# A change to a kernel

A Trainium2 kernel in raw Bass. Each change is traced through the code before it is run; then its result is given, and at the end why.

## The inputs

The reference program's inputs, by name, type and shape:

~~~text
x: float32 [32, 128, 128]
ctx_1024: float32 [32, 128, 128]
L0_xattn_Wq: float32 [128, 128]
L0_xattn_Wk: float32 [128, 128]
L0_xattn_Wv: float32 [128, 128]
L0_xattn_gru_wih: float32 [384, 128]
L0_xattn_gru_whh: float32 [384, 128]
L0_xattn_gru_bih: float32 [384]
L0_xattn_gru_bhh: float32 [384]
L0_xattn_slot_norm_w: float32 [128]
L0_xattn_input_norm_w: float32 [128]
L0_ffn_Wg: float32 [128, 8]
L0_ffn_W1: float32 [8, 128, 512]
L0_ffn_b1: float32 [8, 512]
L0_ffn_W2: float32 [8, 512, 128]
L0_ffn_b2: float32 [8, 128]
~~~

## The kernel

This version passes the check below. Parts that the changes do not touch are left out, as marked.

~~~python
from contextlib import ExitStack
import concourse.bass as bass
from concourse import mybir
F32 = mybir.dt.float32
F32R = mybir.dt.float32r
BF16 = mybir.dt.bfloat16
U32 = mybir.dt.uint32
I32 = mybir.dt.int32
ALU = mybir.AluOpType
ACT = mybir.ActivationFunctionType
AX = mybir.AxisListType
P = 128
def xattn_moe_kernel(nc, x, ctx, proj, gru, columns, Wg, W1, b1, W2, b2, out):
    B, S, D = x.shape
    E, _, F = W1.shape
    TOP = 2
    T = B * S
    CAP = 2 * TOP * T // E
    NTOK = T // P
    GB = 4
    NG = B // GB
    LANES = 4
    ROUNDS = NG // LANES
    ITERS = 3
    GW = GB * S
    FC = F // P
    TILES = TOP * T // P + E - 1
    NJ = TILES + TILES % 2
    SCALE = float(D) ** -0.5
    LOG_P = P.bit_length() - 1
    INVALID = 16384.0
    ln_dram = nc.dram_tensor("ln_rows", [T, D], F32, kind="Internal").ap()
    y_dram = nc.dram_tensor("expert_rows", [TOP * T, D], F32, kind="Internal").ap()
    bias_dram = nc.dram_tensor("bias_parts", [3, E * D], BF16, kind="Internal").ap()
# ... lines 35 to 37 left out
    with ExitStack() as stack:
        def sb(name, shape, dt=F32):
            return stack.enter_context(nc.sbuf_tensor(name, shape, dt))
        def psum(name):
            return stack.enter_context(nc.psum_tensor(name, [P, 512], F32))
        def sem(name):
            return stack.enter_context(nc.semaphore(name))
        def lane_sems(name):
            return [sem(f"{name}{l}") for l in range(LANES)]
# ... lines 47 to 49 left out
        before = sb("before", [P, P], BF16)
        neg_half = sb("neg_half", [P, GB])
        proj_in = sb("proj_in", [P, 3, D])
        gru_in = sb("gru_in", [P, 2, 3, D])
        col_in = sb("col_in", [P, 8])
        wkq = sb("wkq", [P, D])
        wvT = sb("wvT", [P, D])
        gru_hi = sb("gru_hi", [P, 2, 3, D], F32R)
        gru_lo = sb("gru_lo", [P, 2, 3, D], F32R)
        WIH, WHH = 0, 1
        bias_rz = sb("bias_rz", [P, 2])
        bias_hn = sb("bias_hn", [P, 1])
        slot_scale = sb("slot_scale", [P, 1])
# ... lines 63 to 75 left out
        prob = [sb(f"prob{l}", [P, GB, S]) for l in range(LANES)]
        tr = [sb(f"tr{l}", [P, GB, S]) for l in range(LANES)]
        tz = [sb(f"tz{l}", [P, GB, S]) for l in range(LANES)]
        hn = [sb(f"hn{l}", [P, GB, S]) for l in range(LANES)]
        kq = [sb(f"kq{l}", [P, GB, P]) for l in range(LANES)]
        v = [sb(f"v{l}", [P, GB, D + 1]) for l in range(LANES)]
        rms = [sb(f"rms{l}", [P, GB]) for l in range(LANES)]
        peak = [sb(f"peak{l}", [P, GB]) for l in range(LANES)]
        uT, h_hi, h_lo, u_hi, u_lo = (
            [sb(f"{name}{l}", [P, GB, S], dt) for l in range(2)] * 2
            for name, dt in (("uT", F32), ("h_hi", F32R), ("h_lo", F32R), ("u_hi", F32R), ("u_lo", F32R)))
        zsum = [sb(f"zsum{l}", [P, GB]) for l in range(LANES)]
        zinv = [sb(f"zinv{l}", [P, GB]) for l in range(LANES)]
# ... lines 89 to 99 left out
        NP = TOP * NTOK
# ... lines 101 to 105 left out
        restart = sb("restart", [P, E, NTOK])
        at = sb("at", [P, TOP, NTOK])
        mask = sb("mask", [P, TOP, E, NTOK], BF16)
        either = sb("either", [P, E, NTOK], BF16)
# ... lines 110 to 141 left out
        exp2 = sb("exp2", [P, NTOK])
        gate = [sb(f"gate{c}", [P, NTOK]) for c in range(TOP)]
        gsum = sb("gsum", [P, NTOK])
        denom = sb("denom", [P, NTOK])
        RB = 4
        from_col = [sb(f"from_col{b}", [P, 1], U32) for b in range(RB)]
        to_col = [sb(f"to_col{b}", [P, 1], U32) for b in range(RB)]
        rows = [sb(f"rows{b}", [P, D]) for b in range(RB)]
        results = [sb(f"results{b}", [P, D]) for b in range(RB)]
        rowsT = [sb(f"rowsT{b}", [P, P]) for b in range(2)]
        hiddenT = tz[0:2]
        lane_bank = [psum(f"lane_bank{l}") for l in range(LANES)]
        bank_rz, bank_last, bank_hn, bank_xn = (psum(f"bank_{n}") for n in ("rz", "last", "hn", "xn"))
        bank_rows = lane_bank[2:4]
        bank_out = lane_bank[0:2]
        bank_hid = [bank_rz, bank_last]
        s_ident, s_const = sem("ident_set"), sem("const_set")
        s_wload, s_gload, s_wmoe, s_bload = sem("w_loaded"), sem("gru_w_loaded"), sem("moe_w_loaded"), sem("bias_loaded")
        s_wp, s_we = sem("w_product"), sem("w_evacuated")
        s_bcol = sem("bias_columns")
        s_bpart, s_bstore, s_brow, s_bzero = (sem("bias_part"), sem("bias_parts_stored"),
                                             sem("bias_rows_loaded"), sem("bias_rows_zeroed"))
        s_iota, s_iotaf = sem("iotas"), sem("iotas_float")
        s_route, s_mask, s_count = sem("routing_step"), sem("mask"), sem("counts")
        s_hott, s_hot, s_hotv, s_far, s_intile, s_hotrow, s_hotuse, s_table, s_texp = (
            sem(n) for n in ("tile_one_hots", "tile_values", "row_values", "row_distances", "row_in_tile", "row_one_hots", "one_hots_used", "table", "tile_expert"))
        s_shift, s_gexp = sem("logits_shifted"), sem("gate_exps")
        s_gate = sem("gates_step")
# ... lines 170 to 189 left out
        s_pk, s_sub, s_exp, s_zs, s_zi, s_at = (
            sem(n) for n in ("peak", "scores_shifted", "exp", "exp_sum", "exp_inverse", "attn"))
        s_ase, s_ai, s_u, s_un, s_uT, s_uTe = (
            sem(n) for n in ("attn_sum_copied", "attn_inverse", "update_product",
                                   "update_normed", "update_turned", "update_copied"))
        s_R, s_HN, s_Z, s_XN, s_tr, s_hn, s_tz = (
            sem(n) for n in ("r_product", "hn_product", "z_product", "xn_product", "r_tanh", "hn_copied",
                                   "z_tanh"))
        s_hhi, s_hlo, s_ulo = sem("h_high_part"), sem("h_low_part"), sem("update_low_part")
        s_rh, s_npre, s_n, s_hmn, s_zh = (
            sem(n) for n in ("r_times_hn", "n_sum", "n_tanh", "h_minus_n", "z_times"))
# ... lines 201 to 204 left out
        def nth(l, n):
            return LANES * n + l + 1
        def wait_h(eng, l, n):
            if n % ITERS == 0:
                eng.wait_ge(s_h0, nth(l, n // ITERS))
            else:
                eng.wait_ge(s_h, nth(l, n - 1))
        ITER = ["score", "attend", "gates", "update"]
        CYCLE = len(ITER) * ITERS + 1
        LEAD_IN = 3
        SLOTS = LEAD_IN + CYCLE * ROUNDS + LANES
        def slots_of(r):
            start = LEAD_IN + CYCLE * r
            last = r == ROUNDS - 1
            yield "measure", 0, start - (7 if r else 3)
            yield "square", 0, start - 3
            yield "context", 0, start - (3 if r else 2)
            yield "norm", 0, start - 2
            yield "project", 0, start - (2 if r else 1)
            yield "begin", 0, start - (1 if r else 2)
            for i in range(ITERS):
                for k, stage in enumerate(ITER):
                    yield stage, ITERS * r + i, start + len(ITER) * i + k
            yield "finish", 0, start + CYCLE - 1
            yield "weigh", 0, start + CYCLE - 1 + (0 if last else 2)
            yield "route", 0, start + CYCLE - 1 + (1 if last else 7)
            yield "choose", 0, start + CYCLE - 1 + (1 if last else 8)
        plan = {}
        for l in range(LANES):
            for r in range(ROUNDS):
                for stage, n, at_ in slots_of(r):
                    assert (l + at_, stage) not in plan
                    plan[l + at_, stage] = (l, r, n)
        def at_slot(slot):
            return {stage: lrn for (t, stage), lrn in plan.items() if t == slot}
        def num(q, w):
            return q * RB + w
        def turn_of(q, w):
            return q + w // RB
        def wait_pos(eng, s, value):
            if not isinstance(value, int) or value > 0:
                eng.wait_ge(s, value)
        LEAD = 4
        def run_tiles(eng, step):
            last_q = (TILES - 1 - LEAD) // RB
            def plain(j):
                step(j // RB, j % RB, lambda k: 0 <= j + k < TILES)
            for j in range(RB):
                plain(j)
            with eng.Fori(1, last_q) as q:
                for w in range(RB):
                    step(q, w, lambda k: True)
            for j in range(RB * last_q, TILES + 1):
                plain(j)
        def group(t, g):
            return t[:, GB * g:GB * g + GB, :]
        def product_of(l, b):
            at = (D + 1) * (b % 3)
            return (lane_bank[l] if b < 3 else bank_last)[:, at:at + D + 1]
        block = stack.enter_context(nc.Block())
        @block.sync
        def _(sp):
            sp.dma_start(proj_in[:, :, :], proj).then_inc(s_wload, 16)
            sp.dma_start(col_in[:, :], columns).then_inc(s_wload, 16)
            sp.dma_start(group(x2, 0), x_g[0]).then_inc(s_xload[0], 16)
            sp.dma_start(c_in[0][:, :, :], ctx_g[0]).then_inc(s_cload[0], 16)
            sp.dma_start(gru_in[:, :, :, :], gru).then_inc(s_gload, 16)
            for l in range(1, LANES):
                sp.dma_start(group(x2, l), x_g[l]).then_inc(s_xload[l], 16)
                sp.dma_start(c_in[l][:, :, :], ctx_g[l]).then_inc(s_cload[l], 16)
            sp.dma_start(wg_sb[:, :], Wg).then_inc(s_wmoe, 16)
            sp.dma_start(w1_sb[:, :, 0:F], W1.rearrange("e d f -> d e f")).then_inc(s_wmoe, 16)
            sp.dma_start(w1_sb[:, :, F:], b1).then_inc(s_wmoe, 16)
            sp.dma_start(w2_sb[:, :, :, :], W2.rearrange("e (c p) d -> p e c d", p=P)).then_inc(s_wmoe, 16)
            sp.dma_start(b_in[:, :], b2.rearrange("e (q n) -> (e q) n", q=P // E)).then_inc(s_bload, 16)
            sp.wait_ge(s_bpart, 5)
            for k in range(3):
                sp.dma_start(bias_dram[k, :].rearrange("(p n) -> p n", p=P), b_parts[:, k, :]).then_inc(s_bstore, 16)
            sp.wait_ge(s_bstore, 48)
            sp.wait_ge(s_bzero, 1)
            sp.dma_start(b_rows[0:3, :], bias_dram).then_inc(s_brow, 16)
            for slot in range(SLOTS):
                now = at_slot(slot)
                if "route" in now:
                    l, r, _ = now["route"]
                    sp.wait_ge(s_fln, nth(l, r))
                    sp.dma_start(ln_g[LANES * r + l], work[l][:, :, :]).then_inc(s_fst_[l], 16)
                if "begin" in now:
                    l, r, _ = now["begin"]
                    if r + 1 < ROUNDS:
                        g = LANES * (r + 1) + l
                        sp.wait_ge(s_cn, nth(l, r))
                        sp.dma_start(c_in[l][:, :, :], ctx_g[g]).then_inc(s_cload[l], 16)
                        sp.wait_ge(s_xst, nth(l, r))
                        sp.dma_start(group(x2, g), x_g[g]).then_inc(s_xload[l], 16)
            for b in range(RB):
                sp.wait_ge(s_back[b], 16 * len(range(b, TILES, RB)))
            y_c = y_dram.rearrange("(c k b s) d -> c k s b d", c=TOP, b=GB, s=P)
            out_g = out.rearrange("(g b) s d -> g s b d", b=GB)
            def load_results(k):
                if k >= LANES:
                    sp.wait_ge(s_both, k - LANES + 1)
                sp.dma_start(v[k % LANES][:, :, 0:D], y_c[0, k]).then_inc(s_yload[k % LANES], 16)
                sp.dma_start(c_in[k % LANES][:, :, :], y_c[1, k]).then_inc(s_yload[k % LANES], 16)
            for k in range(LANES):
                load_results(k)
            for k in range(NG):
                sp.wait_ge(s_both, k + 1)
                sp.dma_start(out_g[k], group(x2, k)).then_inc(s_out, 16)
                if k + LANES < NG:
                    load_results(k + LANES)
            sp.wait_ge(s_out, 16 * NG)
        @block.tensor
        def _(pe):
            pe.wait_ge(s_wload, 32)
            pe.matmul(bank_rz[:, 0:P], proj_in[:, 0, :], proj_in[:, 1, :], start=True, stop=True).then_inc(s_wp, 1)
            pe.wait_ge(s_ident, 2)
            def turn(bank, src):
                for b in range(GB):
                    last = pe.transpose(bank[:, b * P:(b + 1) * P], src[:, b, :], ident[:, :])
                return last
            def gate_product(bank, side, gate, hi, lo, start, stop):
                pe.matmul(bank[:, :], gru_hi[:, side, gate, :], hi[:, :, :],
                          start=start, stop=False)
                pe.matmul(bank[:, :], gru_lo[:, side, gate, :], hi[:, :, :],
                          start=False, stop=False)
                return pe.matmul(bank[:, :], gru_hi[:, side, gate, :], lo[:, :, :],
                                 start=False, stop=stop)
            def turn_context(l, r):
                pe.wait_ge(s_cn, nth(l, r))
                if r:
                    pe.wait_ge(s_uTe, nth(l, ITERS * r - 1))
                turn(lane_bank[l], work[l]).then_inc(s_cT, 1)
            def turn_x(l, r):
                pe.wait_ge(s_xn_, nth(l, r))
                if r:
                    pe.wait_ge(s_x2, nth(l, r - 1))
                    turn(lane_bank[l], work[l]).then_inc(s_xT, 1)
                else:
                    if l:
                        pe.wait_ge(s_h0, l)
                    turn(bank_hn, uT[l]).then_inc(s_xT, 1)
            def project_kq(l, r, _):
                pe.wait_ge(s_cTe, nth(l, r))
                pe.wait_ge(s_we, 3)
                pe.matmul(lane_bank[l][:, :], wkq[:, :], prob[l][:, :, :], start=True, stop=True)\
                    .then_inc(s_kq, 1)
            for slot in range(SLOTS):
                now = at_slot(slot)
                score, attend, gates = now.get("score"), now.get("attend"), now.get("gates")
                context, project, begin = now.get("context"), now.get("project"), now.get("begin")
                finish, route = now.get("finish"), now.get("route")
                if finish:
                    l, r, _ = finish
                    pe.wait_ge(s_h, nth(l, ITERS * r + ITERS - 1))
                    if r + 1 < ROUNDS:
                        pe.wait_ge(s_ve, nth(l, r + 1))
                    turn(lane_bank[l], hT[l]).then_inc(s_hf, 1)
                if project and not project[1]:
                    project_kq(*project)
                if gates:
                    l, _, n = gates
                    if l or n:
                        pe.wait_ge(s_tz, nth(l, n) - 1)
                    if n == 0:
                        pe.wait_ge(s_we, 6)
                        pe.wait_ge(s_h0, LANES)
                    pe.wait_ge(s_hlo, nth(l, n))
                    gate_product(bank_rz, WHH, 0, h_hi[l], h_lo[l], start=True, stop=False)
                if score:
                    l, _, n = score
                    pe.wait_ge(s_sq, nth(l, n))
                    for b in range(GB):
                        last = pe.matmul(lane_bank[l][:, b:b + 1], work[l][:, b, :], ones_col[:, :],
                                         start=True, stop=True)
                    last.then_inc(s_ssq, 1)
                if begin and not begin[1]:
                    turn_x(*begin[0:2])
                if context and not context[1]:
                    turn_context(*context[0:2])
                if gates:
                    l, _, n = gates
                    pe.wait_ge(s_ulo, nth(l, n))
                    gate_product(bank_rz, WIH, 0, u_hi[l], u_lo[l], start=False, stop=True)\
                        .then_inc(s_R, 1)
                if project and project[1]:
                    project_kq(*project)
                if score:
                    l, _, n = score
                    pe.wait_ge(s_ms, nth(l, n))
                    for b in range(GB):
                        last = pe.matmul(lane_bank[l][:, b * P:(b + 1) * P], hT[l][:, b, :], kq[l][:, b, :],
                                         start=True, stop=True)
                    last.then_inc(s_sc, 1)
                if attend:
                    l, _, n = attend
                    pe.wait_ge(s_at, nth(l, n))
                    if l or n:
                        pe.wait_ge(s_un, nth(l, n) - 1)
                    for b in range(GB):
                        last = pe.matmul(product_of(l, b), prob[l][:, b, :], v[l][:, b, :], start=True, stop=True)
                    last.then_inc(s_u, 1)
                if gates:
                    l, _, n = gates
                    if l or n:
                        pe.wait_ge(s_hn, nth(l, n) - 1)
                    gate_product(bank_hn, WHH, 2, h_hi[l], h_lo[l], start=True, stop=True)\
                        .then_inc(s_HN, 1)
                if route:
                    l, r, _ = route
                    pe.wait_ge(s_fln, nth(l, r))
                    turn(lane_bank[l], work[l]).then_inc(s_fT, 1)
                if context and context[1]:
                    turn_context(*context[0:2])
                if project:
                    l, r, _ = project
                    pe.wait_ge(s_kqe, nth(l, r))
                    for b in range(GB):
                        last = pe.matmul(lane_bank[l][:, b * D:(b + 1) * D], prob[l][:, b, :], wvT[:, :],
                                         start=True, stop=True)
                    last.then_inc(s_v, 1)
                if begin and begin[1]:
                    turn_x(*begin[0:2])
                if score:
                    l, _, n = score
                    pe.wait_ge(s_scs, nth(l, n))
                    turn(lane_bank[l], work[l]).then_inc(s_scT, 1)
                if gates:
                    l, _, n = gates
                    pe.wait_ge(s_tr, nth(l, n))
                    gate_product(bank_rz, WHH, 1, h_hi[l], h_lo[l], start=True, stop=False)
                if attend:
                    l, _, n = attend
                    pe.wait_ge(s_un, nth(l, n))
                    turn(lane_bank[l], work[l]).then_inc(s_uT, 1)
                if gates:
                    l, _, n = gates
                    gate_product(bank_rz, WIH, 1, u_hi[l], u_lo[l], start=False, stop=True)\
                        .then_inc(s_Z, 1)
                if route:
                    l, r, _ = route
                    pe.wait_ge(s_fTe, nth(l, r))
                    pe.wait_ge(s_wmoe, 64)
                    for b in range(GB):
                        last = pe.matmul(lane_bank[l][:, b * E:(b + 1) * E], prob[l][:, b, :], wg_sb[:, :],
                                         start=True, stop=True)
                    last.then_inc(s_lg, 1)
                if gates:
                    l, _, n = gates
                    if l or n:
                        pe.wait_ge(s_npre, nth(l, n) - 1)
                    gate_product(bank_xn, WIH, 2, u_hi[l], u_lo[l], start=True, stop=True)\
                        .then_inc(s_XN, 1)
            pe.wait_ge(s_const, 2)
            pe.wait_ge(s_mask, 3)
            for counted, bank in ((either, bank_hid[0]), (mask[:, 0], bank_xn)):
                pe.matmul(bank[:, 0:E * NTOK], before[:, :], counted[:, :, :], start=True, stop=True)
                pe.matmul(bank[:, E * NTOK:2 * E * NTOK], ones_bf[:, :], counted[:, :, :],
                          start=True, stop=True).then_inc(s_count, 1)
            table = bank_hn[:, 0:2 * NJ]
            pe.wait_ge(s_iotaf, 5)
            pe.matmul(table, zero_bf[:, 0:P], zero_bf[:, :], start=True, stop=False).then_inc(s_hotuse, 2)
            with pe.Fori(0, NP // 16) as q:
                for b in range(2):
# ... lines 469 to 471 left out
                    for i in range(8):
                        last = pe.matmul(table, hot_row[b][:, i, :], hot_value[b][:, i, :],
                                         start=False, stop=False)
                    last.then_inc(s_hotuse, 1)
            pe.matmul(table, zero_bf[:, 0:P], zero_bf[:, :], start=False, stop=True).then_inc(s_table, 1)
            pe.wait_ge(s_brow, 16)
            pe.wait_ge(s_texp, 1)
            def turn_rows(q, w):
                pe.wait_ge(s_rows[w % RB], 16 * (turn_of(q, w) + 1))
                wait_pos(pe, s_xe, num(q, w) - 1)
                pe.transpose(bank_rows[w % 2][:, 0:P], rows[w % RB][:, :], ident[:, :]).then_inc(s_xp, 1)
            def first_layer(q, w):
                pe.wait_ge(s_w1, num(q, w) + 1)
                pe.wait_ge(s_xe, num(q, w) + 1)
                wait_pos(pe, s_ge, num(q, w) - 1)
                for c in range(FC):
                    last = pe.matmul(bank_hid[w % 2][:, c * P:(c + 1) * P], w1_now[w % 2][:, c * P:(c + 1) * P],
                                     rowsT[w % 2][:, :], start=True, stop=True)
                last.then_inc(s_hp, 1)
            def second_layer(q, w):
                e = pe.value_load(tile_expert[0:1, bass.ds(num(q, w), 1)], min_val=0, max_val=E - 1)
                pe.wait_ge(s_ge, num(q, w) + 1)
                wait_pos(pe, s_ye, num(q, w) - 1)
                pe.matmul(bank_out[w % 2][:, 0:D], ones_bf[:, :], b_rows[:, bass.ds(e * D, D)],
                          start=True, stop=False)
                for c in range(FC):
                    last = pe.matmul(bank_out[w % 2][:, 0:D], hiddenT[w % 2][:, c, :],
                                     w2_flat[:, bass.ds(e * F + c * D, D)], start=False, stop=(c == FC - 1))
                last.then_inc(s_yp, 1)
            turn_rows(0, 0)
            turn_rows(0, 1)
            first_layer(0, 0)
            def pe_step(q, w, has):
                if has(1):
                    first_layer(q, w + 1)
                if has(2):
                    turn_rows(q, w + 2)
                if has(0):
                    second_layer(q, w)
            run_tiles(pe, pe_step)
        @block.scalar
        def _(act):
            def copy_context(l, r):
                act.wait_ge(s_cT, nth(l, r))
                act.activation(prob[l][:, :, :], lane_bank[l][:, :], ACT.Copy).then_inc(s_cTe, 1)
            def copy_x(l, r):
                act.wait_ge(s_xT, nth(l, r))
                act.activation(hT[l][:, :, :], (lane_bank[l] if r else bank_hn)[:, :], ACT.Copy).then_inc(s_h0, 1)
            def copy_kq(l, r, _):
                act.wait_ge(s_kq, nth(l, r))
                act.wait_ge(s_bcol, 3)
                act.activation(kq[l][:, :, :], lane_bank[l][:, :], ACT.Copy, scale=slot_scale[:, :])\
                    .then_inc(s_kqe, 1)
            for slot in range(SLOTS):
                now = at_slot(slot)
                score, attend, gates, update = (now.get(k) for k in ITER)
                context, project, begin = now.get("context"), now.get("project"), now.get("begin")
                square, route = now.get("square"), now.get("route")
                if score:
                    l, r, n = score
                    wait_h(act, l, n)
                    if r and n == ITERS * r + 2:
                        act.wait_ge(s_fst_[l], 16 * r)
                    act.activation(work[l][:, :, :], hT[l][:, :, :], ACT.Square).then_inc(s_sq, 1)
                if attend:
                    l, _, n = attend
                    wait_h(act, l, n)
                    if nth(l, n) > 2:
                        act.wait_ge(s_Z, nth(l, n) - 2)
                    act.activation(h_hi[l][:, :, :], hT[l][:, :, :], ACT.Copy).then_inc(s_hhi, 1)
                if square:
                    l, r, _ = square
                    act.wait_ge(s_cload[l], 16 * (r + 1))
                    for b in range(GB):
                        last = act.activation(prob[l][:, b, :], c_in[l][:, b, :], ACT.Square,
                                              accum_out=csum[l][:, b:b + 1])
                    last.then_inc(s_csq, 1)
                if project and not project[1]:
                    copy_kq(*project)
                if begin and not begin[1]:
                    copy_x(*begin[0:2])
                if context and not context[1]:
                    copy_context(*context[0:2])
                if update:
                    l, _, n = update
                    act.wait_ge(s_npre, nth(l, n))
                    act.activation(tr[l][:, :, :], tr[l][:, :, :], ACT.Tanh, bias=col_in[:, 2:3])\
                        .then_inc(s_n, 1)
                if project and project[1]:
                    copy_kq(*project)
                if gates:
                    l, _, n = gates
                    act.wait_ge(s_R, nth(l, n))
                    if n == 0:
                        act.wait_ge(s_bcol, 3)
                    act.activation(tr[l][:, :, :], bank_rz[:, :], ACT.Tanh, bias=bias_rz[:, 0:1], scale=0.5)\
                        .then_inc(s_tr, 1)
                    act.wait_ge(s_HN, nth(l, n))
                    act.activation(hn[l][:, :, :], bank_hn[:, :], ACT.Identity, bias=bias_hn[:, :])\
                        .then_inc(s_hn, 1)
                if context and context[1]:
                    copy_context(*context[0:2])
                if begin and begin[1]:
                    copy_x(*begin[0:2])
                if project:
                    l, r, _ = project
                    act.wait_ge(s_v, nth(l, r))
                    act.activation(v[l][:, :, 0:D], lane_bank[l][:, :].rearrange("p (b d) -> p b d", b=GB), ACT.Copy)\
                        .then_inc(s_ve, 1)
                if route:
                    l, r, _ = route
                    act.wait_ge(s_fT, nth(l, r))
                    act.activation(prob[l][:, :, :], lane_bank[l][:, :], ACT.Copy).then_inc(s_fTe, 1)
                if attend:
                    l, _, n = attend
                    act.wait_ge(s_uT, nth(l, n))
                    act.activation(uT[l][:, :, :], lane_bank[l][:, :], ACT.Copy)
                    if nth(l, n) > 2:
                        act.wait_ge(s_XN, nth(l, n) - 2)
                    act.activation(u_hi[l][:, :, :], lane_bank[l][:, :], ACT.Copy)\
                        .then_inc(s_uTe, 1)
                if score:
                    l, _, n = score
                    act.wait_ge(s_sub, nth(l, n))
                    act.activation(prob[l][:, :, :], prob[l][:, :, :], ACT.Exp).then_inc(s_exp, 1)
                if gates:
                    l, _, n = gates
                    act.wait_ge(s_Z, nth(l, n))
                    act.activation(tz[l][:, :, :], bank_rz[:, :], ACT.Tanh, bias=bias_rz[:, 1:2], scale=0.5)\
                        .then_inc(s_tz, 1)
            act.wait_ge(s_shift, 2)
            act.activation(exps[:, :, :], exps[:, :, :], ACT.Exp).then_inc(s_gexp, 1)
            act.activation(exp2[:, :], exp2[:, :], ACT.Exp).then_inc(s_gexp, 1)
            for k in range(NP // 8):
                act.wait_ge(s_hott, k + 1)
                act.wait_ge(s_hotuse, k + 1)
                act.activation(hot_value[k % 2][:, :, NJ:2 * NJ], hot_tile[k % 2][:, :, :], ACT.Copy,
                               scale=row_f[:, :]).then_inc(s_hotv, 1)
            def copy_rows(q, w):
                act.wait_ge(s_xp, num(q, w) + 1)
                wait_pos(act, s_hp, num(q, w) - 1)
                act.activation(rowsT[w % 2][:, :], bank_rows[w % 2][:, 0:P], ACT.Copy).then_inc(s_xe, 1)
            def gelu(q, w):
                act.wait_ge(s_hp, num(q, w) + 1)
                wait_pos(act, s_yp, num(q, w) - 1)
                for c in range(FC):
                    last = act.activation(hiddenT[w % 2][:, c, :], bank_hid[w % 2][:, c * P:(c + 1) * P], ACT.Gelu,
                                          bias=w1_now[w % 2][:, F + c:F + c + 1])
                last.then_inc(s_ge, 1)
            copy_rows(0, 0)
            copy_rows(0, 1)
            def act_step(q, w, has):
                if has(0):
                    gelu(q, w)
                if has(2):
                    copy_rows(q, w + 2)
            run_tiles(act, act_step)
        @block.vector
        def _(dve):
            def spread(column):
                return column[:, :].unsqueeze(2).to_broadcast([P, GB, P])
            def bank3(bank):
                return bank[:, :].rearrange("p (b s) -> p b s", b=GB)
            def first3(l):
                return lane_bank[l][:, 0:3 * (D + 1)].rearrange("p (b d) -> p b d", b=3)
            dve.wait_ge(s_wload, 32)
            dve.tensor_tensor(bias_rz[:, :], col_in[:, 0:2], col_in[:, 3:5], ALU.add).then_inc(s_we, 1)
            dve.wait_ge(s_we, 1)
            dve.tensor_scalar(bias_rz[:, :], bias_rz[:, :], 0.5, None, ALU.mult).then_inc(s_bcol, 1)
            dve.tensor_scalar(bias_hn[:, :], col_in[:, 5:6], 0.5, None, ALU.mult).then_inc(s_bcol, 1)
            dve.tensor_scalar(slot_scale[:, :], col_in[:, 6:7], SCALE, None, ALU.mult).then_inc(s_bcol, 1)
            dve.tensor_scalar(wvT[:, :], proj_in[:, 2, :], col_in[:, 7:8], None, ALU.mult).then_inc(s_we, 1)
            dve.wait_ge(s_wp, 1)
            dve.tensor_scalar(wkq[:, :], bank_rz[:, 0:P], col_in[:, 7:8], None, ALU.mult).then_inc(s_we, 1)
            dve.wait_ge(s_gload, 16)
            dve.tensor_scalar(gru_in[:, WHH, 2, :], gru_in[:, WHH, 2, :], 0.5, None, ALU.mult).then_inc(s_we, 1)
            dve.wait_ge(s_we, 4)
            dve.tensor_copy(gru_hi[:, :, :, :], gru_in[:, :, :, :]).then_inc(s_we, 1)
            dve.wait_ge(s_we, 5)
            dve.tensor_tensor(gru_lo[:, :, :, :], gru_in[:, :, :, :], gru_hi[:, :, :, :].bitcast(F32),
                              ALU.subtract).then_inc(s_we, 1)
            def bias_parts():
                dve.wait_ge(s_bload, 16)
                dve.tensor_copy(b_parts[:, 0, :], b_in[:, :]).then_inc(s_bpart, 1)
                dve.wait_ge(s_bpart, 1)
                dve.tensor_tensor(b_rest[:, 0, :], b_in[:, :], b_parts[:, 0, :], ALU.subtract).then_inc(s_bpart, 1)
                dve.wait_ge(s_bpart, 2)
                dve.tensor_copy(b_parts[:, 1, :], b_rest[:, 0, :]).then_inc(s_bpart, 1)
                dve.wait_ge(s_bpart, 3)
                dve.tensor_tensor(b_rest[:, 1, :], b_rest[:, 0, :], b_parts[:, 1, :], ALU.subtract)\
                    .then_inc(s_bpart, 1)
                dve.wait_ge(s_bpart, 4)
                dve.tensor_copy(b_parts[:, 2, :], b_rest[:, 1, :]).then_inc(s_bpart, 1)
            def moments_of(g, l, times, st, mo, ve):
                for b in range(GB):
                    last = dve.bn_stats(stats[l][:, b, :], x2[:, GB * g + b, :])
                last.then_inc(st, 1)
                dve.wait_ge(st, times)
                for b in range(GB):
                    last = dve.bn_aggr(moments[l][:, b, :], stats[l][:, b, :])
                last.then_inc(mo, 1)
                dve.wait_ge(mo, times)
                dve.tensor_scalar(rstd[l][:, :], moments[l][:, :, 1], 1e-5, None, ALU.add).then_inc(ve, 1)
            def normed(g, l, to, done):
                for b in range(GB):
                    last = dve.tensor_scalar(to[:, b, :], x2[:, GB * g + b, :], moments[l][:, b, 0:1],
                                             rstd[l][:, b:b + 1], ALU.subtract, ALU.mult)
                last.then_inc(done, 1)
            def norm_x2(l, r, _):
                dve.wait_ge(s_frs, nth(l, r))
                dve.wait_ge(s_uT, nth(l, ITERS * (r + 1) + (-1 if r + 1 == ROUNDS else 1)))
                normed(LANES * r + l, l, work[l], s_fln)
            def mean_square(l, r, _):
                dve.wait_ge(s_csq, nth(l, r))
                dve.tensor_scalar(crms[l][:, :], csum[l][:, :], 1.0 / D, 1e-6, ALU.mult, ALU.add)\
                    .then_inc(s_cms, 1)
            def measure_x(l, r, _):
                dve.wait_ge(s_xload[l], 16 * (r + 1))
                moments_of(LANES * r + l, l, nth(l, r), s_xst, s_xmo, s_xve)
            def norm_x(l, r, _):
                dve.wait_ge(s_xrs, nth(l, r))
                if r:
                    dve.wait_ge(s_cT, nth(l, r))
                elif l >= 2:
                    dve.wait_ge(s_xT, l - 1)
                normed(LANES * r + l, l, work[l] if r else uT[l], s_xn_)
            def choose_experts(l, r, _):
                g = LANES * r + l
                dve.wait_ge(s_lg, nth(l, r))
                dve.tensor_copy(group(logits, g),
                                lane_bank[l][:, 0:GB * E].rearrange("p (b e) -> p b e", b=GB))\
                    .then_inc(s_lge, 1)
                dve.wait_ge(s_lge, nth(l, r))
# ... lines 705 to 711 left out
                last.then_inc(s_topi, 1)
            for slot in range(SLOTS):
                now = at_slot(slot)
                score, attend, update = now.get("score"), now.get("attend"), now.get("update")
                measure, square, context = now.get("measure"), now.get("square"), now.get("context")
                norm, finish, weigh = now.get("norm"), now.get("finish"), now.get("weigh")
                route, choose = now.get("route"), now.get("choose")
                if slot == 6:
                    bias_parts()
                if square and square[1]:
                    mean_square(*square)
                if attend:
                    l, _, n = attend
                    dve.wait_ge(s_exp, nth(l, n))
                    dve.tensor_reduce(zsum[l][:, :], prob[l][:, :, :], AX.X, ALU.add).then_inc(s_zs, 1)
                    dve.wait_ge(s_zs, nth(l, n))
                    dve.reciprocal(zinv[l][:, :], zsum[l][:, :]).then_inc(s_zi, 1)
                if finish:
                    l, r, _ = finish
                    xg = group(x2, LANES * r + l)
                    dve.wait_ge(s_hf, nth(l, r))
                    dve.tensor_tensor(xg, bank3(lane_bank[l]), xg, ALU.add).then_inc(s_x2, 1)
                if update:
                    l, _, n = update
                    dve.wait_ge(s_tr, nth(l, n))
                    dve.wait_ge(s_hn, nth(l, n))
                    dve.scalar_tensor_tensor(tr[l][:, :, :], tr[l][:, :, :], 1.0, hn[l][:, :, :],
                                             ALU.add, ALU.mult).then_inc(s_rh, 1)
                if score:
                    l, _, n = score
                    dve.wait_ge(s_ssq, nth(l, n))
                    dve.tensor_scalar(rms[l][:, :], lane_bank[l][:, 0:GB], 1.0 / D, 1e-6, ALU.mult, ALU.add)\
                        .then_inc(s_ms, 1)
                if update:
# ... lines 746 to 775 left out
                if attend:
# ... lines 777 to 786 left out
                    dve.tensor_scalar(work[l][:, 3, :], product_of(l, 3)[:, 0:D], ainv[l][:, 3:4], None, ALU.mult)\
                        .then_inc(s_un, 1)
                if score:
                    l, _, n = score
                    dve.wait_ge(s_scT, nth(l, n))
                    dve.tensor_reduce(peak[l][:, :], bank3(lane_bank[l]), AX.X, ALU.max).then_inc(s_pk, 1)
                    dve.wait_ge(s_pk, nth(l, n))
                    dve.tensor_tensor(prob[l][:, :, :], bank3(lane_bank[l]), spread(peak[l]), ALU.subtract)\
                        .then_inc(s_sub, 1)
                if update:
                    l, _, n = update
                    dve.wait_ge(s_hmn, nth(l, n))
                    dve.wait_ge(s_tz, nth(l, n))
                    dve.scalar_tensor_tensor(hn[l][:, :, :], tz[l][:, :, :], 1.0, hn[l][:, :, :],
                                             ALU.add, ALU.mult).then_inc(s_zh, 1)
                    dve.wait_ge(s_zh, nth(l, n))
                    dve.scalar_tensor_tensor(hT[l][:, :, :], hn[l][:, :, :], 0.5, tr[l][:, :, :],
                                             ALU.mult, ALU.add).then_inc(s_h, 1)
                if norm and norm[1]:
                    norm_x(*norm)
# ... lines 807 to 809 left out
            def link(ins):
                steps[0] += 1
                ins.then_inc(s_route, 1)
                dve.wait_ge(s_route, steps[0])
            def per_token(t):
                return t.unsqueeze(1).to_broadcast([P, E, NTOK])
            def per_expert(t):
                return t.unsqueeze(2).to_broadcast([P, E, NTOK])
# ... lines 818 to 829 left out
            def places(to, running, bank):
                in_tile_count = bank[:, 0:E * NTOK].rearrange("p (e t) -> p e t", e=E)
                total = bank[:, E * NTOK:2 * E * NTOK]
                link(dve.tensor_tensor_scan(running.rearrange("p e t -> p (e t)"),
                                            restart[:, :, :].rearrange("p e t -> p (e t)"), total, 0.0,
                                            ALU.mult, ALU.add))
                link(dve.tensor_tensor(to, running, total.rearrange("p (e t) -> p e t", e=E), ALU.subtract))
                link(dve.tensor_tensor(to, to, in_tile_count, ALU.add))
            def pick(to, of):
                link(dve.tensor_tensor(picked[:, :, :, :], of, mask[:, :, :, :], ALU.mult))
                link(dve.tensor_reduce(to, picked[:, :, :, :].rearrange("p c e t -> p c t e"), AX.X, ALU.add))
# ... lines 841 to 856 left out
            with dve.Fori(0, NP // 16) as q:
                for b in range(2):
# ... lines 859 to 867 left out
                    dve.tensor_tensor(hot_value[b][:, :, 0:NJ], hot_tile[b][:, :, :],
                                      iota_b[:, bass.ds(16 * q + 8 * b + 1, 8)].unsqueeze(2)
                                      .to_broadcast([P, 8, NJ]), ALU.mult).then_inc(s_hot, 1)
            dve.tensor_tensor(ended[:, :, :], tile_end[0:1, :].unsqueeze(1).to_broadcast([1, NJ, E]),
                              iota_f[0:1, 0:NJ].unsqueeze(2).to_broadcast([1, NJ, E]), ALU.is_le)\
# ... lines 873 to 887 left out
            def from_column(q, w):
                if not (isinstance(q, int) and turn_of(q, w) == 0):
                    dve.wait_ge(s_rows[w % RB], 16 * turn_of(q, w))
                dve.tensor_copy(from_col[w % RB][:, :], from_rows[:, bass.ds(num(q, w), 1)]).then_inc(s_fcol, 1)
            def to_column(q, w):
                if not (isinstance(q, int) and turn_of(q, w) == 0):
                    dve.wait_ge(s_back[w % RB], 16 * turn_of(q, w))
                dve.tensor_copy(to_col[w % RB][:, :], to_rows[:, bass.ds(num(q, w), 1)]).then_inc(s_tcol, 1)
            def copy_w1(q, w):
                e = dve.value_load(tile_expert[0:1, bass.ds(num(q, w), 1)], min_val=0, max_val=E - 1)
                wait_pos(dve, s_ge, num(q, w) - 1)
                wait_pos(dve, s_hp, num(q, w) - 1)
                dve.tensor_copy(w1_now[w % 2][:, :], w1_flat[:, bass.ds(e * (F + FC), F + FC)]).then_inc(s_w1, 1)
            def copy_results(q, w):
                dve.wait_ge(s_yp, num(q, w) + 1)
                dve.tensor_copy(results[w % RB][:, :], bank_out[w % 2][:, 0:D]).then_inc(s_ye, 1)
# ... lines 904 to 916 left out
            def glink(ins):
                gsteps[0] += 1
                ins.then_inc(s_gate, 1)
                dve.wait_ge(s_gate, gsteps[0])
# ... lines 921 to 928 left out
            def dve_step(q, w, has):
                if has(LEAD):
                    from_column(q, w + LEAD)
                if has(2):
                    copy_w1(q, w + 2)
                if has(0):
                    to_column(q, w)
                    copy_results(q, w)
            run_tiles(dve, dve_step)
            for k in range(NG):
                dve.wait_ge(s_yload[k % LANES], 32 * (k // LANES + 1))
                for c, y in enumerate((v[k % LANES], c_in[k % LANES])):
                    if c:
                        dve.wait_ge(s_first, k + 1)
                    for b in range(GB):
                        t = GB * k + b
                        last = dve.scalar_tensor_tensor(x2[:, t, :], y[:, b, 0:D], gate[c][:, t:t + 1], x2[:, t, :],
                                                        ALU.mult, ALU.add)
                    last.then_inc(s_both if c else s_first, 1)
        @block.gpsimd
        def _(pool):
# ... lines 950 to 971 left out
            def inverse_root(column, ready, done, times):
                pool.wait_ge(ready, times)
                pool.tensor_tensor(column[:, :], column[:, :], neg_half[:, :], ALU.pow).then_inc(done, 1)
            for slot in range(SLOTS):
# ... lines 976 to 999 left out
                if "attend" in now:
# ... lines 1001 to 1005 left out
                    pool.tensor_tensor(u_lo[l][:, :, :], uT[l][:, :, :], u_hi[l][:, :, :].bitcast(F32),
                                       ALU.subtract).then_inc(s_ulo, 1)
                if "weigh" in now:
                    l, r, _ = now["weigh"]
# ... lines 1010 to 1020 left out
            def gather(q, w):
                pool.wait_ge(s_fcol, num(q, w) + 1)
                wait_pos(pool, s_xp, num(q, w) - RB + 1)
                pool.sem_inc(s_go, 1)
                pool.indirect_dma_start(rows[w % RB][:, :], None, ln_dram,
                                        bass.IndirectOffsetOnAxis(ap=from_col[w % RB][:, 0:1], axis=0))\
                    .then_inc(s_rows[w % RB], 16)
            def scatter(q, w):
                pool.wait_ge(s_tcol, num(q, w) + 1)
                pool.wait_ge(s_ye, num(q, w) + 1)
                pool.sem_inc(s_go, 1)
                pool.indirect_dma_start(y_dram, bass.IndirectOffsetOnAxis(ap=to_col[w % RB][:, 0:1], axis=0),
                                        results[w % RB][:, :], None, bounds_check=TOP * T - 1, oob_is_err=False)\
                    .then_inc(s_back[w % RB], 16)
            for j in range(LEAD):
                gather(0, j)
            def pool_step(q, w, has):
                if has(LEAD):
                    gather(q, w + LEAD)
                if has(0):
                    scatter(q, w)
            run_tiles(pool, pool_step)
def kernel(**inputs):
# ... lines 1044 to 1050 left out
    D = w["Wq"].shape[0]
    def turned(m):
        return m.reshape(3, D, D).transpose(2, 0, 1)
# ... lines 1054 to 1061 left out
    for name, a in laid_out.items():
        a = _np.ascontiguousarray(a)
        arrays[f"in_{name}"] = a
        args.append(nc.dram_tensor(f"in_{name}", a.shape, _mybir.dt.from_np(a.dtype), kind="ExternalInput").ap())
    out = nc.dram_tensor("out_0", tuple(inputs["x"].shape), F32, kind="ExternalOutput").ap()
# ... lines 1067 to 1070 left out
~~~

## The check

Each version is built for the chip and then run in the instruction-level simulator with its race detector on. The run must end, and the outputs must be finite and agree with the reference within bounds. A version can fail by a data race, a semaphore race, a deadlock, NaN or inf, wrong values, a read of memory that it has not written, or a refusal by the build. The simulator fills memory that was never written with NaN and refuses most reads of bytes that still belong to an earlier tile. The race detector takes semaphore waits and drains, with what follows from them, as order. Queue order serves between TensorE's matmuls and transposes, except in the row-tile case below; on another engine it does not order a compute instruction's write after an earlier compute instruction's read, whatever the distance. It also counts as data races, when nothing orders them, two engines on one PSUM bank and 32-partition quadrant, reads included; two matmuls from different row tiles of one tiling mode into one bank and quadrant; and two Pool instructions in which different Q7 cores both read or both write the same 16 partitions, the cores being counted from each operand's start partition. A wait on an engine's compute instruction covers its earlier compute instructions. Most reads of SBUF or PSUM bytes last written under another tensor's name are refused, padding included.

## Change 1, to the kernel above

~~~diff
--- before.py
+++ after.py
@@ -151,10 +151,10 @@
         rowsT = [sb(f"rowsT{b}", [P, P]) for b in range(2)]
         hiddenT = tz[0:2]
         lane_bank = [psum(f"lane_bank{l}") for l in range(LANES)]
-        bank_rz, bank_last, bank_hn, bank_xn = (psum(f"bank_{n}") for n in ("rz", "last", "hn", "xn"))
+        bank_r, bank_z, bank_hn, bank_xn = (psum(f"bank_{n}") for n in ("r", "z", "hn", "xn"))
         bank_rows = lane_bank[2:4]
         bank_out = lane_bank[0:2]
-        bank_hid = [bank_rz, bank_last]
+        bank_hid = [bank_r, bank_z]
         s_ident, s_const = sem("ident_set"), sem("const_set")
         s_wload, s_gload, s_wmoe, s_bload = sem("w_loaded"), sem("gru_w_loaded"), sem("moe_w_loaded"), sem("bias_loaded")
         s_wp, s_we = sem("w_product"), sem("w_evacuated")
@@ -235,6 +235,8 @@
                 for stage, n, at_ in slots_of(r):
                     assert (l + at_, stage) not in plan
                     plan[l + at_, stage] = (l, r, n)
+        def so_far(stage, slot):
+            return sum(t <= slot and name == stage for t, name in plan)
         def at_slot(slot):
             return {stage: lrn for (t, stage), lrn in plan.items() if t == slot}
         def num(q, w):
@@ -260,7 +262,7 @@
             return t[:, GB * g:GB * g + GB, :]
         def product_of(l, b):
             at = (D + 1) * (b % 3)
-            return (lane_bank[l] if b < 3 else bank_last)[:, at:at + D + 1]
+            return (lane_bank[l] if b < 3 else bank_z)[:, at:at + D + 1]
         block = stack.enter_context(nc.Block())
         @block.sync
         def _(sp):
@@ -317,7 +319,7 @@
         @block.tensor
         def _(pe):
             pe.wait_ge(s_wload, 32)
-            pe.matmul(bank_rz[:, 0:P], proj_in[:, 0, :], proj_in[:, 1, :], start=True, stop=True).then_inc(s_wp, 1)
+            pe.matmul(bank_r[:, 0:P], proj_in[:, 0, :], proj_in[:, 1, :], start=True, stop=True).then_inc(s_wp, 1)
             pe.wait_ge(s_ident, 2)
             def turn(bank, src):
                 for b in range(GB):
@@ -365,12 +367,12 @@
                 if gates:
                     l, _, n = gates
                     if l or n:
-                        pe.wait_ge(s_tz, nth(l, n) - 1)
+                        pe.wait_ge(s_tr, nth(l, n) - 1)
                     if n == 0:
                         pe.wait_ge(s_we, 6)
                         pe.wait_ge(s_h0, LANES)
                     pe.wait_ge(s_hlo, nth(l, n))
-                    gate_product(bank_rz, WHH, 0, h_hi[l], h_lo[l], start=True, stop=False)
+                    gate_product(bank_r, WHH, 0, h_hi[l], h_lo[l], start=True, stop=False)
                 if score:
                     l, _, n = score
                     pe.wait_ge(s_sq, nth(l, n))
@@ -385,7 +387,7 @@
                 if gates:
                     l, _, n = gates
                     pe.wait_ge(s_ulo, nth(l, n))
-                    gate_product(bank_rz, WIH, 0, u_hi[l], u_lo[l], start=False, stop=True)\
+                    gate_product(bank_r, WIH, 0, u_hi[l], u_lo[l], start=False, stop=True)\
                         .then_inc(s_R, 1)
                 if project and project[1]:
                     project_kq(*project)
@@ -399,8 +401,8 @@
                 if attend:
                     l, _, n = attend
                     pe.wait_ge(s_at, nth(l, n))
-                    if l or n:
-                        pe.wait_ge(s_un, nth(l, n) - 1)
+                    if so_far("gates", slot - 1):
+                        pe.wait_ge(s_tz, so_far("gates", slot - 1))
                     for b in range(GB):
                         last = pe.matmul(product_of(l, b), prob[l][:, b, :], v[l][:, b, :], start=True, stop=True)
                     last.then_inc(s_u, 1)
@@ -429,17 +431,15 @@
                     l, _, n = score
                     pe.wait_ge(s_scs, nth(l, n))
                     turn(lane_bank[l], work[l]).then_inc(s_scT, 1)
-                if gates:
-                    l, _, n = gates
-                    pe.wait_ge(s_tr, nth(l, n))
-                    gate_product(bank_rz, WHH, 1, h_hi[l], h_lo[l], start=True, stop=False)
                 if attend:
                     l, _, n = attend
                     pe.wait_ge(s_un, nth(l, n))
                     turn(lane_bank[l], work[l]).then_inc(s_uT, 1)
                 if gates:
                     l, _, n = gates
-                    gate_product(bank_rz, WIH, 1, u_hi[l], u_lo[l], start=False, stop=True)\
+                    pe.wait_ge(s_un, so_far("attend", slot))
+                    gate_product(bank_z, WHH, 1, h_hi[l], h_lo[l], start=True, stop=False)
+                    gate_product(bank_z, WIH, 1, u_hi[l], u_lo[l], start=False, stop=True)\
                         .then_inc(s_Z, 1)
                 if route:
                     l, r, _ = route
@@ -564,7 +564,7 @@
                     act.wait_ge(s_R, nth(l, n))
                     if n == 0:
                         act.wait_ge(s_bcol, 3)
-                    act.activation(tr[l][:, :, :], bank_rz[:, :], ACT.Tanh, bias=bias_rz[:, 0:1], scale=0.5)\
+                    act.activation(tr[l][:, :, :], bank_r[:, :], ACT.Tanh, bias=bias_rz[:, 0:1], scale=0.5)\
                         .then_inc(s_tr, 1)
                     act.wait_ge(s_HN, nth(l, n))
                     act.activation(hn[l][:, :, :], bank_hn[:, :], ACT.Identity, bias=bias_hn[:, :])\
@@ -597,7 +597,7 @@
                 if gates:
                     l, _, n = gates
                     act.wait_ge(s_Z, nth(l, n))
-                    act.activation(tz[l][:, :, :], bank_rz[:, :], ACT.Tanh, bias=bias_rz[:, 1:2], scale=0.5)\
+                    act.activation(tz[l][:, :, :], bank_z[:, :], ACT.Tanh, bias=bias_rz[:, 1:2], scale=0.5)\
                         .then_inc(s_tz, 1)
             act.wait_ge(s_shift, 2)
             act.activation(exps[:, :, :], exps[:, :, :], ACT.Exp).then_inc(s_gexp, 1)
@@ -642,7 +642,7 @@
             dve.tensor_scalar(slot_scale[:, :], col_in[:, 6:7], SCALE, None, ALU.mult).then_inc(s_bcol, 1)
             dve.tensor_scalar(wvT[:, :], proj_in[:, 2, :], col_in[:, 7:8], None, ALU.mult).then_inc(s_we, 1)
             dve.wait_ge(s_wp, 1)
-            dve.tensor_scalar(wkq[:, :], bank_rz[:, 0:P], col_in[:, 7:8], None, ALU.mult).then_inc(s_we, 1)
+            dve.tensor_scalar(wkq[:, :], bank_r[:, 0:P], col_in[:, 7:8], None, ALU.mult).then_inc(s_we, 1)
             dve.wait_ge(s_gload, 16)
             dve.tensor_scalar(gru_in[:, WHH, 2, :], gru_in[:, WHH, 2, :], 0.5, None, ALU.mult).then_inc(s_we, 1)
             dve.wait_ge(s_we, 4)
~~~

### Trace

1. The diff, hunk by hunk.
 - PSUM names: `bank_rz`, `bank_last` become `bank_r`, `bank_z`; `bank_hid` becomes `[bank_r, bank_z]`. Still four lane banks plus four.
 - New helper `so_far(stage, slot)`, which counts keys of `plan`.
 - `product_of(l, 3)` now lies in `bank_z[:, 0:129]`.
 - The start-up weight product and its evacuation into `wkq` use `bank_r`.
 - Gates, first r product: the wait on `s_tz` at nth-1 becomes `s_tr` at nth-1; the target is `bank_r`.
 - Gates, second r product: target `bank_r`.
 - Attend: the wait `s_un` nth-1 becomes `s_tz >= so_far("gates", slot - 1)` when that is non-zero.
 - Gates, z: the early hidden-side product and its `s_tr` wait go; both z products now stand after the attend transposes, behind `pe.wait_ge(s_un, so_far("attend", slot))`, into `bank_z`.
 - ScalarE: the r tanh reads `bank_r`, the z tanh reads `bank_z`.

2. Slot numbers. `start = 3 + 13r`; lane l, iteration i has score at start+4i+l, attend one later, gates two later. Write k = nth(l, n).
 - Round 0 attends: k=1 at slot 4, k=2 at 5, ..., k=12 at 15. Gates: k=1 at 5, ..., k=12 at 16.
 - Round 1 has start 16: attend k=13 at 17, gates k=13 at 18.
 - Slot 16 therefore has gates and no attend; slot 17 has attend and no gates.
 - The assertion on `plan` allows one lane per stage and slot, so `so_far` counts stage instances, which run in k order.

3. Does `so_far` agree with the semaphore counts? `s_tz` has one increment per gates, at the z tanh. `s_un` is shown once per attend, and the unchanged `pe.wait_ge(s_un, nth(l, n))` treats it as one per attend. At slot 5, `so_far("attend", 5)` = 2 and `so_far("gates", 4)` = 0; at slot 6 they are 3 and `so_far("gates", 5)` = 1; at slot 16, attend gives 12; at slot 17, `so_far("gates", 16)` = 12. All can be reached, and each counts only instances of this or earlier slots.

4. `bank_z`, first trips. Slot 4: attend k=1 writes product 3 with no earlier user of the bank. TensorE then waits `s_un >= 1` before its transposes. Slot 5: attend k=2 has a zero count, so no wait is emitted, and the old `s_un` wait is gone. Can it overwrite product 3 of k=1 while VectorE reads it? No: the slot 4 wait `pe.wait_ge(s_un, nth(l, n))` stands earlier in TensorE's own program.

5. `bank_z`, same slot. In slot 5 attend k=2 writes the bank, VectorE scales `product_of(l, 3)[:, 0:D]` into `work` and increments `s_un`, and the z products of k=1 follow. Their wait is `s_un >= 2`, so VectorE's read is finished. VectorE's other reads of product 3, if any, sit in the left-out lines before that increment on the same engine; a wait on an engine's compute instruction covers its earlier compute instructions. The first z matmul has `start=True`. The Trainium skill's PSUM page says this clears the written bits of the whole bank on the quadrants and overwrites, so the leftover 129 columns do not enter the sum. The six z matmuls are adjacent, with nothing else writing the bank among them.

6. `bank_z`, next slot. Slot 6: attend k=3 waits `s_tz >= 1`, so ScalarE has finished reading z of k=1 before the bank is overwritten. Middle trip, slot 10: attend k=7 waits `so_far("gates", 9)` = 5, which is the gates instance of slot 9. Around the gap: slot 16 writes z of k=12; attend k=13 at slot 17 waits for 12; slot 18 attend k=14 waits 12 again, and product 3 of k=13 was released by the `s_un >= 13` wait of slot 17. The last gates of a run, with no attend in its slot, waits for the full attend count, already met. No collision or overwrite on this bank.

7. `bank_r`. Slot 5 gates k=1: the earlier user is the start-up product, read by VectorE into `wkq`, third increment of `s_we`. With n=0 the line `pe.wait_ge(s_we, 6)` covers it. Slot 6 gates k=2: `s_tr >= 1` means that the tanh read of r for k=1 is done. Does anything write `bank_r` between `s_R` and that tanh? The z products used to; now nothing does, which is why the removed `s_tr >= k` wait has no hazard left to guard in this bank. The r accumulation stays open across other matmuls, but these go to other banks; the `start=True` of attend on `bank_z` clears bits there only.

8. Other hazards that the removed waits might have covered by implication.
 - `h_hi`, `h_lo`, shared by lanes l and l+2: ScalarE writes `h_hi` for k after `s_Z >= k-2`. Program order on TensorE puts r, hn and z of the hidden side before `s_Z`, so this still marks the last use. `s_hhi`'s consumers inherit it.
 - `u_hi`: ScalarE waits `s_XN >= k-2`, and XN remains the last reader.
 - `uT`: ScalarE's rewrite for k follows `s_uT`, which TensorE raises after its `s_ulo` wait of gates k-2 in an earlier slot; that covers Pool's read.
 - `tr`, `tz`: ScalarE's write follows `s_R` or `s_Z`, both behind `s_hlo` of the same lane and iteration, which follows the lane's previous update through `s_h`.
 - `bank_hn`, `bank_xn`: their waits on `s_hn` and `s_npre` are untouched.
 - `lane_bank[l]` in attend: the order comes from `s_at` and the lane's exp chain, not from the removed `s_un` wait.

9. Could the new waits deadlock? The attend wait at slot t needs at the latest ScalarE's z tanh, the last line of ScalarE's slot t-1. That needs `s_Z` of t-1, already issued by TensorE, and ScalarE's earlier work in t-1: `s_uT`, and exp, which needs `s_sub`, which needs `s_scT` of t-1. None of these needs slot t of TensorE. The old code waited for the same tanh even earlier, at the top of gates in slot t. Only slot 17 is newly earlier: `s_tz >= 12`, from slot 16. ScalarE's slot 16 waits on `s_R`, `s_HN`, `s_cT`, `s_xT`, `s_kq` and `s_v` are all raised by TensorE no later than slot 16. The z wait on `s_un` repeats one that TensorE has already passed in the transposes. No cycle.

10. After the slots. The count matmuls write `bank_hid[0]` = `bank_r` after `s_mask`; its producing lines are left out, as are the evacuations. On shown lines, VectorE's updates wait for both `s_tr` and `s_tz`. `bank_hid[1]` = `bank_z` was last read by VectorE and is now last read by ScalarE's z tanh; is `first_layer` still ordered? It waits on `s_xe` from ScalarE's `copy_rows`, later on that engine than every tanh, and on `s_w1` from VectorE after its loop. Closed both ways.

11. Operands and values. Shapes, dtypes and engines are unchanged: [P, 512] fp32 banks, ScalarE reading PSUM, bias column 1 for z. The printed lines keep no use of `bank_rz` or `bank_last`. The z sum has the same six terms in the same order, and the r sum likewise.

12. Weighing. No step leaves a fault. The riskiest new access is the attend product written into `bank_z` after the preceding slot's z tanh read it; `pe.wait_ge(s_tz, so_far("gates", slot - 1))` closes it, and the reverse direction is closed by `pe.wait_ge(s_un, so_far("attend", slot))`. The forecast is a pass, with the left-out lines as the remaining doubt.

Verdict before the run: it passes the check (chance of passing: 92 in 100).

### Result

The version failed with a data race.

~~~text
PsumBankConflict: PSUM bank conflict (core 0): PE WRITE(bank_z) and the earlier Activation READ(bank_z) both use PSUM bank 5, partitions 0-31, and nothing orders them: the earlier instruction is Activation instruction #279 and engine PE is only synchronized with Activation instructions through #278.
Prior Instruction I-3139 : ACT Activation wait:S[z_product]>=23 out=[dt.float32@tz2_set:[[512, 128], [1, 512]]] in=[dt.float32@bank_z_set:[[512, 128], [1, 512]], dt.float32@bias_rz_set+1:[[2, 128], [1, 1]], 0.5, 0] func=ActivationFunctionType.Tanh  update:S[z_tanh]++1
Current Instruction I-1584 :  PE Matmult wait:S[update_normed]>=24 out=[dt.float32@bank_z_set:[[512, 128], [1, 512]]] in=[dt.float32r@h_hi1_set:[[512, 128], [1, 512]], dt.float32r@gru_hi_set+512:[[768, 128], [1, 128]]] start_tensor_calc=True stop_tensor_calc=False tile_size=(128, 128) tile_position=(0, 0) 
~~~

## Trying a fix

The message pairs TensorE's write of `bank_z`, the first hidden-side z product of gates k=24 (`update_normed` >= 24), with ScalarE's z tanh of k=23 (`z_product` >= 23), instruction #279; TensorE is ordered only through #278. Round 1 starts at slot 16, so attend k=24 is at slot 28 and gates k=24 at slot 29, without an attend. The last `s_tz` wait, at slot 28, asks for `so_far("gates", 27)` = 22. At slot 29 `s_un >= 24` covers VectorE's reads but not this tanh, and `s_tr >= 23` precedes the tanh on ScalarE. Deleting gates' `s_tz` wait at nth-1 set this off. Slot 16 has the same gap, hidden by project's `s_kqe`. The z write itself must wait for tanh k-1; a wait beside it serves every slot, whereas attend's cannot.

~~~diff
--- before.py
+++ after.py
@@ -439,4 +439,6 @@
                     l, _, n = gates
                     pe.wait_ge(s_un, so_far("attend", slot))
+                    if l or n:
+                        pe.wait_ge(s_tz, nth(l, n) - 1)
                     gate_product(bank_z, WHH, 1, h_hi[l], h_lo[l], start=True, stop=False)
                     gate_product(bank_z, WIH, 1, u_hi[l], u_lo[l], start=False, stop=True)\
~~~

Before z of k=24 TensorE now waits `s_tz >= 23`, which covers instruction #279; slot 16 waits for 11 directly. The awaited tanh belongs to the preceding ScalarE slot and needs only TensorE work already issued, so no cycle appears. Where attend shares the slot, the wait repeats its count. Early r products stay in `bank_r`. The count matmuls follow VectorE's updates, likely through `s_mask`. Remaining doubt rests on the left-out lines after the slots, which this run did not reach. Chance of passing: 94 in 100.

The patched version passed the check.

The pass confirms the diagnosis: z of k=24 now waits for ScalarE's tanh of k=23, real order and a cure, though the patched version was not run on a chip. The try's sentence that the awaited tanh belongs to the preceding ScalarE slot does not hold for gates k=13 at slot 18: there it is the tanh of k=12 in slot 16, two slots back, so its TensorE work is likewise already issued. "Deleting gates' `s_tz` wait at nth-1 set this off" names half: the removed `s_tr` wait at nth, before z, would also have kept the order. No needed overlap is given up; at slot 16 the wait only makes existing cover direct, so the run proves nothing separate there.

## Why change 1 failed

The rule comes from the check: two engines on one PSUM bank and quadrant need order, and a wait on VectorE's counter orders TensorE against ScalarE only as far as VectorE was itself ordered after ScalarE, directly or through another engine, which for `s_un >= 24` does not reach tanh 23. Before the change, `pe.wait_ge(s_tr, nth(l, n))` stood before z, and on ScalarE the r tanh of k follows the z tanh of k-1. The Trainium skill's PSUM page says such an overlap raises `PSUM_COLLISION`, with mostly wrong reads.

The trace in hindsight. Step 6 went wrong. It said "The last gates of a run, with no attend in its slot, waits for the full attend count, already met. No collision or overwrite on this bank." That count says nothing of ScalarE's tanh of the preceding z. Attend after z, z after attend and attend after attend were tested, never z after z without an attend between.

Slot 16 is covered earlier still than by `s_kqe`: `pe.wait_ge(s_sq, nth(l, n))` for score k=13 follows tanh 11 on ScalarE. Slot 29, which step 2 did not list, has neither a score nor a project to give such cover.

Step 7 judged the removed `s_tr` wait for `bank_r` alone, missing that ScalarE's order made it guard the z tanh as well. Step 9 noticed that the old gates waited for the same tanh, yet used this only against deadlock. Step 12's "No step leaves a fault" falls with step 6; its two waits do close the two directions that it names, but z after z is neither of them. The patched version adds that third direction.

To carry over. When a wait on a shared PSUM bank is moved under another pipeline stage's condition, check each slot in which that stage does not run, gaps between rounds and the last trip alike, for every pair of users, including a stage against its own previous instance. For each removed wait, list what it also covered through the other engine's order.
